# A change to a kernel

A Trainium2 kernel in raw Bass for eight cores. Each change is traced through the code before it is run; then its result is given, and at the end why.

## The inputs

From the reference program:

~~~python
kernel_name = 'mk_seq_preln_d1_jaxref_2048_46e308'
~~~

The reference program's inputs, by name, type and shape, before any split over the cores:

~~~text
L0_attn_x: float32 [4, 4096, 2048]
L0_attn_Wq: float32 [2048, 2048]
L0_attn_Wk: float32 [2048, 2048]
L0_attn_Wv: float32 [2048, 2048]
L0_attn_Wo: float32 [2048, 2048]
L0_attn_norm_w: float32 [2048]
L0_ffn_gate_w: float32 [8, 2048]
L0_ffn_w1: float32 [8, 1024, 2048]
L0_ffn_w2: float32 [8, 2048, 1024]
L0_ffn_w3: float32 [8, 1024, 2048]
L0_ffn_ws1: float32 [1024, 2048]
L0_ffn_ws2: float32 [2048, 1024]
L0_ffn_ws3: float32 [1024, 2048]
~~~

## The kernel

This version passes the check below. Parts that the changes do not touch are left out, as marked.

~~~python
from collections import deque
import numpy as np
import concourse.bass as bass
import concourse.mybir as mybir
from concourse.bass_utils import run_bass_kernel_spmd
from concourse.alu_op_type import AluOpType as OP
F32 = mybir.dt.float32
BF16 = mybir.dt.bfloat16
I32 = mybir.dt.int32
U32 = mybir.dt.uint32
AF = mybir.ActivationFunctionType
AX = mybir.AxisListType
# ... lines 13 to 17 left out
NX = 8
SLOTS = NX * CAP
# ... lines 20 to 26 left out
BLOCKS += [(e, CAP // 128, [(0, 256), (256, CAP - 256)]) for e in range(NX)]
# ... lines 28 to 45 left out
AUSE = [ABUF[:_a].count(ABUF[_a]) for _a in range(24)]
MIXES = ((), (0,), (1, 2), (3,), (4, 5), (6,), (7, 8), (9,))
QH = [(0, 0), (1, 0), (0, 1), (1, 1), (0, 2), (1, 2), (2, 0), (2, 1), (2, 2), (3, 0), (3, 1), (3, 2),
      (4, 0), (4, 1), (0, 3), (4, 2)]
for _h in range(3, H):
    QH += [(1, _h), (2, _h), (3, _h)] + ([(0, _h + 1)] if _h + 1 < H else []) + [(4, _h)]
NG = len(QH)
SLOT = {qh: g for g, qh in enumerate(QH)}
NT = [4 if q else 3 for q, h in QH]
NS = [4 if q in (1, 2, 3) else 3 for q, h in QH]
ON, PH, TC = [], [], []
_at = {}
_on = _tc = 0
for _g, (_q, _h) in enumerate(QH):
    PH.append(_at.get(_h))
    TC.append(_tc)
    _tc += NS[_g]
# ... lines 63 to 69 stand in the diff
for _g in range(15, NG):
# ... lines 71 to 77 stand in the diff
WVUSE = ((1, 3, 5, 7), (0, 2, 4, 6))
# ... lines 79 to 85 stand in the diff
CPY = {}
for _j in range(24):
# ... lines 88 to 94 stand in the diff
COPIES = [("wo", i) for i in range(16)] + sorted(CPY, key=CPY.get)
COPY_AT = {g: [] for g in range(NG)}
for _i, _c in enumerate(COPIES):
    COPY_AT[COPY0 + _i * (SLOT[2, 15] - COPY0) // len(COPIES)].append(_c)
LATE = ((1, 2), (3, 4), (6,))
def t_count(g, n):
    return TC[g] + n + 1
def own(g):
# ... lines 103 to 108 stand in the diff
    units = VAT.get(g, ())
    return units[len(v_first(g)):]
def ln_index(q, i):
    return i if q == 0 else 3 + (q - 1) * 4 + i
def ln_tile(L):
    return (0, L) if L < 3 else (1 + (L - 3) // 4, (L - 3) % 4)
class Kernel:
    def __init__(self):
        nc = self.nc = bass.Bass("TRN2", target_bir_lowering=False)
        din = lambda n, s: nc.dram_tensor(n, s, F32, kind="ExternalInput").ap()
        self.x_own = din("x_own", [TOK, D])
        self.x_pre = din("x_pre", [PRE, D])
        self.wq_t = din("wq_t", [H, 128, D])
# ... lines 122 to 137 left out
        at = lambda n, s, dt, o: nc.alloc_sbuf_tensor_at(n, s, dt, offset=SB0 + o)
# ... lines 139 to 149 left out
        self.wq = [at("wq%d" % i, [128, D], BF16, 179200 + 4096 * i) for i in range(2)] + [self.wq3]
# ... lines 151 to 155 left out
        self.th = at("th", [128, 512], BF16, o)
# ... lines 157 to 160 left out
        self.kT = at("kT", [128, 512], BF16, o + 10368)
# ... lines 162 to 182 left out
        self.lg = at("lg", [128, 8], F32, o + 3872)
        self.mx = at("mx", [128, 8], F32, o + 3904)
        self.ix = at("ix", [128, 8], U32, o + 3936)
        self.ex = at("ex", [128, 8], F32, o + 3968)
        self.rt = at("rt", [128, 16], F32, o + 4000)
        self.m12 = at("m12", [128, 2, 8], F32, o + 4064)
        self.mr = at("mr", [128, 2, 8], F32, o + 4128)
        self.sel = at("sel", [128, 8], BF16, o + 4192)
        self.cnt = at("cnt", [128, 8], F32, o + 4224)
        self.r8 = at("r8", [128, 8], F32, o + 4256)
        self.idx = at("idx", [128, 16, 2], I32, o + 4288)
        self.wts = at("wts", [128, 16, 2], F32, o + 4416)
        self.cov = at("cov", [128, 16, 8], F32, o + 4544)
        self.flag = at("flag", [128, 8], I32, o + 5056)
        self.Gs = at("Gs", [128, 2, 4], F32, o + 5216)
        self.rows = at("rows", [128, 8], I32, o + 5376)
        self.wide = at("wide", [128, 8], I32, o + 5408)
        self.mvp = at("mvp", [128, NX1, 4], F32, o + 5440)
        self.rcol = at("rcol", [128, 32], F32, o + 5248)
        self.g0 = [at("g0_%d" % i, [128, 8, 512], BF16, p) for i, p in enumerate((114688, 122880))]
        self.xg = [at("xg%d" % i, [128, 16, CAP], BF16, 20480 * i) for i in range(2)]
        self.xst = [at("xst%d" % i, [128, D], BF16, 40960 + 4096 * i) for i in range(5)]
        self.gb = at("gb", [128, 8, CAP], BF16, 114688)
        self.eos = [at("eos%d" % i, [128, D], BF16, p) for i, p in enumerate((124928, 131072))]
        self.sil = [at("sil%d" % i, [128, 512], BF16, o + 1024 + 1024 * i) for i in range(2)]
        self.s3x = [at("s3x%d" % i, [128, 4, D], BF16, p) for i, p in enumerate((0, 40960))]
        self.g3 = [at("g3_%d" % i, [128, 8, 512], BF16, p) for i, p in enumerate((20480, 28672))]
        gg = [at("gg%d" % i, [128, D], BF16, p)
              for i, p in enumerate((16384, 36864, 57344, 114688, 118784, 61440))]
        self.gg = [gg[0:2], gg[2:4], gg[4:6]]
        self.acc = [self.y1[0], self.y1[1]]
# ... lines 214 to 223 left out
        self.ps = nc.alloc_psum_tensor("ps", [128, 8, 512], F32)
# ... lines 225 to 255 left out
        self.t_k = sem("t_k")
# ... lines 257 to 265 left out
        self.a_kT = sem("a_kT")
# ... lines 267 to 269 left out
        self.a_sq = sem("a_sq")
        self.v_mask = sem("v_mask")
# ... lines 272 to 277 left out
        self.v_qt = sem("v_qt")
        self.v_T = sem("v_T")
# ... lines 280 to 322 left out
        self.banks = deque([(0, None), (1, None), (2, None)])
        self.bank = {}
# ... lines 325 to 331 left out
    def tiles(self, t, nt):
        return self.part(t, 0, [[128, nt], [64, 2], [1, 64]])
    def pbf(self, b):
        return self.ps[:, b, :].bitcast(BF16)
    def take(self, t, key, freed):
        b, cond = self.banks.popleft()
        if cond:
            t.wait_ge(cond[0], cond[1])
        self.banks.append((b, freed))
        self.bank[key] = b
        return b
    def pe_ln(self, t, L):
        q, i = ln_tile(L)
        t.wait_ge(self.v_xn1, L + 1)
        for hf in range(2):
            b = self.take(t, ("ln", L, hf), (self.a_ln, 2 * L + hf + 1))
            for k in range(8):
                ins = t.transpose(self.pbf(b)[:, k * 128:(k + 1) * 128],
                                  self.xp[L % NSTG][:, (8 * hf + k) * 128:(8 * hf + k + 1) * 128],
                                  self.iden[:, :])
            ins.then_inc(self.t_ln, 1)
    def x_of(self, q):
        return self.xT[q - 1] if q else self.xpT
    def pe_k(self, t, g):
        q, h = QH[g]
        w = 512 if q else PRE
        t.wait_ge(self.d_wk[WBUF[h]], 16 * WUSE[h])
        t.wait_ge(self.a_ln, 2 * (ln_index(q, 3 if q else 2) + 1))
        b = self.take(t, ("k", g), (self.a_th1, g + 1))
        for k in range(16):
# ... lines 362 to 377 stand in the diff
        n = VN[u]
        m = 1 if (q, a) == (0, 1) else 2
        w, c = WVBUF[j], WVUSE[WVBUF[j]].index(j)
        t.wait_ge(self.a_ln, 2 * (ln_index(q, 2 * a + m - 1) + 1))
        b = self.take(t, ("v", n), (self.a_v, n + 1))
        for i in range(m):
            r = (2 * a + i) * 128
            for k in range(16):
                if i == 0 and k % 8 == 0:
                    t.wait_ge(self.d_wv[w][k // 8], 16 * (c + 1))
                ins = t.matmul(self.ps[:, b, i * 256:(i + 1) * 256], self.x_of(q)[:, k, r:r + 128],
                               self.wv[w][:, k * 256:(k + 1) * 256], start=(k == 0), stop=(k == 15))
        ins.then_inc(self.t_v, 1)
# ... lines 391 to 394 left out
    def pe_wo(self, t, n, dg, f0=0, f1=16):
        if f0 == 0:
            t.wait_ge(self.a_sq, own(SLOT[n // 4 + 1, 15]))
            self.take(t, ("wo", n, dg), (self.v_y1, 4 * n + dg + 1))
        b = self.bank["wo", n, dg]
# ... lines 400 to 408 left out
    def pe_x2(self, t, n, take):
        t.wait_ge(self.v_xn2, n + 1)
        for hf in range(2):
            b = take(t, ("x2", n, hf), (self.a_x2, 2 * n + hf + 1))
            for k in range(8):
                ins = t.transpose(self.pbf(b)[:, k * 128:(k + 1) * 128],
# ... lines 415 to 417 left out
    def pe_gate(self, t, n, take):
        t.wait_ge(self.a_x2, 2 * n + 2)
        b = take(t, ("gate", n), (self.v_lg, n + 1))
# ... lines 421 to 424 left out
    def pe_rank(self, t, n, take):
        t.wait_ge(self.v_sel, n + 1)
        b = take(t, ("rank", n), (self.v_cnt, n + 1))
# ... lines 428 to 430 left out
    def pe_left(self, t, step, take):
        if step == 1:
            self.pe_gate(t, 14, take)
        elif step == 2:
            self.pe_x2(t, 15, take)
        elif step == 3:
            self.pe_rank(t, 14, take)
            self.pe_gate(t, 15, take)
        elif step == 6:
            self.pe_rank(t, 15, take)
    def pe_ss(self, t, g):
        q, h = QH[g]
        t.wait_ge(self.a_sq, own(g))
        if own(g) == 64:
            t.wait_ge(self.a_rc, 1)
        for i in range(4):
            c = 4 * (q - 1) + i
            ins = t.matmul(self.ps[:, 7, c:c + 1], self.sq[:, i * 128:(i + 1) * 128], self.ones[:, 0:1],
                           start=(own(g) == 1 and i == 0), stop=(h == 15), skip_group_check=True)
# ... lines 450 to 459 stand in the diff
        t.wait_ge(self.v_qt, own(g))
        if own(g) > 1:
            t.wait_ge(self.v_mask, own(g) - 1)
        for i in range(4):
            c = i * 128
            ins = t.matmul(self.ps[:, 3, c:c + 128], self.kd[:, c:c + 128],
                           self.qt[own(g) % 2][:, c:c + 128], start=True, stop=True)
        ins.then_inc(self.t_sc, 1)
    def pe_u(self, t, g):
        q, h = QH[g]
        t.wait_ge(self.a_kT, g + 1)
        t.wait_ge(self.a_v, VN[h // 2, q, 1] + 1)
        if g:
            t.wait_ge(self.v_T, TC[g])
        for i in range(NS[g]):
            ins = t.matmul(self.ps[:, 5, i * 128:(i + 1) * 128], self.kT[:, i * 128:(i + 1) * 128],
                           self.v_tile(g, i), start=True, stop=True)
        ins.then_inc(self.t_u, 1)
    def pe_o(self, t, g):
        t.wait_ge(self.v_mask, own(g))
        t.wait_ge(self.a_sp, 4 * own(g))
        if own(g) > 1:
            t.wait_ge(self.a_sq, own(g) - 1)
        for i in range(4):
            c = i * 128
            t.matmul(self.ps[:, 6, c:c + 128], self.v_tile(g, i), self.scb[:, c:c + 128],
                     start=True, stop=False)
            ins = t.matmul(self.ps[:, 6, c:c + 128], self.Sp[:, c:c + 128],
                           self.qt[own(g) % 2][:, c:c + 128], start=False, stop=True)
# ... lines 489 to 507 stand in the diff
                self.pe_wo(t, 0, 0, 0, 12)
            if before:
                self.pe_o(t, g - 1)
            for u in v_first(g):
# ... lines 512 to 540 stand in the diff
                if (n, dg) == (0, 3):
                    self.pe_o(t, NG - 1)
                if (n, dg) == (1, 0):
                    self.pe_ss(t, NG - 1)
                if n == 0 and dg == 0:
                    t.wait_ge(self.d_cst, 32)
                if dg == 0 and n >= 2:
                    self.pe_gate(t, n - 2, self.take)
                if dg == 3 and n >= 2:
                    self.pe_rank(t, n - 2, self.take)
                if dg == 3 and n >= 1:
                    self.pe_x2(t, n - 1, self.take)
        self.pe_ffn(t)
        t.wait_ge(self.v_flag, 1)
        r = t.value_load(self.flag[0:1, 0:1])
        with t.If(r > CAP):
            self.pe_general(t)
    def pe_xg(self, t, e):
        for j in range(5):
            n = 5 * e + j
            t.wait_ge(self.d_xst[j], 16 * (e + 1))
            for hf in range(2):
                b = self.take(t, ("xg", n, hf), (self.v_xg if hf else self.a_xg, n + 1))
                for k in range(8):
                    ins = t.transpose(self.pbf(b)[:, k * 128:(k + 1) * 128],
                                      self.xst[j][:, (8 * hf + k) * 128:(8 * hf + k + 1) * 128],
                                      self.iden[:, :])
            ins.then_inc(self.t_xg, 1)
    def pe_ffn(self, t):
        self.banks.appendleft((7, (self.a_rc, 2)))
        for b in range(NB):
# ... lines 572 to 589 stand in the diff
                    self.pe_fifth(t, b, False)
    def pe_hidden(self, t, b, splits):
        if 0 < b < NB - 1:
            t.wait_ge(self.a_xg, 5 * b)
            t.wait_ge(self.v_xg, 5 * b)
        for ic in range(8):
            for wh in range(2):
                c = 24 * b + 2 * ic + wh
                t.wait_ge(self.d_wr[c % NRING], 16 * (c // NRING + 1))
                for s, (off, w) in enumerate(splits):
                    n = HN[b, ic, s]
                    if b == 0 and ic == 0 and wh == 0:
# ... lines 602 to 604 left out
                    bk = self.take(t, (wh, b, ic, s), (self.v_g, n) if wh else (self.a_sil, n))
# ... lines 606 to 608 left out
                    for k in range(16):
                        if b == 0:
                            rhs = self.s0x[s][:, :, k * 128:(k + 1) * 128]
                        elif b < NB - 1:
# ... lines 613 to 618 left out
            if b == 0 and ic < 3:
                for step in LATE[ic]:
                    self.pe_left(t, step, self.take)
# ... lines 622 to 638 left out
    def pe_y(self, t, b, tt, dg):
# ... lines 640 to 642 left out
        elif b < NB - 1:
# ... lines 644 to 647 left out
        bk = self.take(t, ("y", b, tt, dg), freed)
# ... lines 649 to 657 left out
    def pe_fifth(self, t, b, some):
        for dg in range(4):
# ... lines 660 to 663 left out
            bk = self.take(t, ("y", b, 4, dg), (self.v_eo, m) if dg % 2 else (self.a_eo, m))
# ... lines 665 to 667 left out
    def pe_general(self, t):
        ps = self.ps
        t.wait_ge(self.f_go, 1)
        n = 0
        for e in range(NX):
# ... lines 673 to 697 left out
    def act_ln(self, a, L):
        q, i = ln_tile(L)
        for hf in range(2):
            a.wait_ge(self.t_ln, 2 * L + hf + 1)
            b = self.bank["ln", L, hf]
            a.copy(self.x_of(q)[:, 8 * hf:8 * hf + 8, i * 128:(i + 1) * 128],
                   self.pbf(b).rearrange("p (k t) -> p k t", t=128)).then_inc(self.a_ln, 1)
    def act_rs(self, a, tiles):
        for L in tiles:
            a.wait_ge(self.v_ag1, L + 1)
            a.activation(self.mvp[:, L, 2:3], self.mvp[:, L, 1:2], AF.Ln, bias=EPS_LN).then_inc(self.a_tmp, 1)
            self.na_tmp += 1
        a.wait_ge(self.a_tmp, self.na_tmp)
        for L in tiles:
            a.activation(self.mvp[:, L, 3:4], self.mvp[:, L, 2:3], AF.Exp, scale=-0.5).then_inc(self.a_rs1, 1)
# ... lines 713 to 726 left out
    def act_v(self, a, u):
        j, q, p = u
        n = VN[u]
        m = 1 if (q, p) == (0, 1) else 2
        r = (4 * q - 1 if q else 0) + 2 * p
        if j >= 2 and q == 0:
            a.wait_ge(self.t_u, SLOT[0, 2 * j - 3] + 1)
        elif j >= 2:
            a.wait_ge(self.t_o, own(SLOT[q, 2 * j - 3]))
        a.wait_ge(self.t_v, n + 1)
        a.copy(self.v[j % 2][:, r:r + m, :],
               self.ps[:, self.bank["v", n], 0:256 * m].rearrange("p (i e) -> p i e", e=256)
               ).then_inc(self.a_v, 1)
    def act_gates(self, a, g):
        a.wait_ge(self.a_th1, g + 1)
        if g:
            a.wait_ge(self.v_scan, g)
        src = self.tiles(self.th, NT[g])
        a.activation(self.halves(self.AB, 1, 520, NT[g]), src, AF.Tanh, scale=0.25, bias=0.25)
        a.activation(self.halves(self.AB, 261, 520, NT[g]), src, AF.Exp, scale=-0.5,
                     bias=-0.5).then_inc(self.a_w, 1)
    def act_th1(self, a, g):
        w = 128 * NT[g]
        a.wait_ge(self.t_k, g + 1)
# ... lines 751 to 754 left out
        a.activation(self.th[:, 0:w], self.ps[:, self.bank["k", g], 0:w], AF.Tanh,
                     scale=0.5).then_inc(self.a_th1, 1)
    def act_ob(self, a, g):
        q, h = QH[g]
        a.wait_ge(self.t_o, own(g))
        if own(g) > 1:
            a.wait_ge(self.t_ss, own(g) - 1)
        if (q, h) == (1, 4):
            a.wait_ge(self.t_ln, 2 * NX1)
        if (q, h) == (1, 13):
            a.wait_ge(self.d_zero, 16 * (SLOTS // 128))
        if (q, h) == (1, 11):
            a.wait_ge(self.t_k, SLOT[4, 2] + 1)
        if (q, h) == (1, 12):
            a.wait_ge(self.t_q, own(SLOT[4, 2]))
        if (q, h) == (1, 14):
            a.wait_ge(self.t_v, VN[6, 4, 1] + 1)
        a.mul(self.ob[:, h, (q - 1) * 512:q * 512], self.ps[:, 6, :], self.nw[:, h:h + 1])
        a.activation(self.sq[:, :], self.ps[:, 6, :], AF.Square).then_inc(self.a_sq, 1)
    def act_x2(self, a, n):
# ... lines 775 to 777 left out
        for hf in range(2):
            a.wait_ge(self.t_x2, 2 * n + hf + 1)
            a.copy(self.x2_of(n)[:, 1024 * hf:1024 * (hf + 1)],
                   self.pbf(self.bank["x2", n, hf])).then_inc(self.a_x2, 1)
    def act_ex(self, a, n):
        a.wait_ge(self.v_mx, n + 1)
        if n:
            a.wait_ge(self.v_idx, n)
        a.activation(self.ex[:, :], self.mx[:, :], AF.Exp, bias=self.rt[:, 0:1],
                     accum_out=self.rt[:, 1:2]).then_inc(self.a_ex, 1)
    def act_kt(self, a, g):
        w = 128 * NS[g]
# ... lines 790 to 796 stand in the diff
        a.wait_ge(self.v_T, t_count(PH[g], NS[PH[g]] - 1))
        if own(g) > 1:
            a.wait_ge(self.t_o, own(g) - 1)
        for i in range(4):
            if i:
                a.wait_ge(self.v_T, t_count(g, i - 1))
            src = self.Tt[:, i - 1, :] if i else self.T[:, h % 3, :]
            a.mul(self.Sp[:, i * 128:(i + 1) * 128], src, self.Gs[:, g % 2, i:i + 1]).then_inc(self.a_sp, 1)
# ... lines 805 to 834 stand in the diff
            before = g > 0 and QH[g - 1][0] > 0
            tiles = LN_AT.get(g - 1, ())
            if g + 1 < NG:
# ... lines 838 to 869 stand in the diff
                self.act_rs(a, LN_AT[g])
        self.act_rcol(a, 0, 12, 63)
        self.act_ob(a, NG - 1)
        self.act_rcol(a, 12, 16, 64)
        for n in range(1, 16):
            self.act_rs2(a, n - 1)
            if n >= 2:
                self.act_ex(a, n - 2)
            self.act_x2(a, n - 1)
        self.act_rs2(a, 15)
        self.act_ffn(a)
        a.wait_ge(self.v_flag, 1)
        r = a.value_load(self.flag[0:1, 0:1])
        with a.If(r > CAP):
            a.wait_ge(self.f_go, 1)
            for n in range(8 * 4 * NX):
# ... lines 886 to 889 left out
    def act_ffn(self, a):
        for b, (e, nt, splits) in enumerate(BLOCKS):
            for ic in range(8):
                for s, (off, w) in enumerate(splits):
# ... lines 894 to 897 left out
                    a.activation(self.sil[n % 2][:, 0:w], self.ps[:, self.bank[0, b, ic, s], 0:w],
# ... lines 899 to 903 left out
            if b < NX:
                for j in range(5):
                    n = 5 * b + j
                    a.wait_ge(self.t_xg, n + 1)
                    a.copy(self.xg[b % 2][:, 0:8, j * 128:(j + 1) * 128],
                           self.pbf(self.bank["xg", n, 0]).rearrange("p (k t) -> p k t", t=128)
                           ).then_inc(self.a_xg, 1)
            if 0 < b < NB - 1:
                for tt in range(nt):
# ... lines 913 to 915 left out
                    for dg in (0, 2):
                        a.wait_ge(self.t_y, YN[b, tt, dg])
                        a.copy(self.eos[m % 2][:, dg * 512:(dg + 1) * 512],
                               self.ps[:, self.bank["y", b, tt, dg], :]).then_inc(self.a_eo, 1)
    def dve_stats(self, v, L):
        v.wait_ge(self.d_xp[L % NSTG], 16 * (L // NSTG + 1))
        if L:
            v.wait_ge(self.v_ag1, L)
        for j in range(4):
            ins = v.bn_stats(self.st1[:, 6 * j:6 * j + 6], self.xp[L % NSTG][:, 512 * j:512 * (j + 1)])
        ins.then_inc(self.v_tmp, 1)
        self.nv_tmp += 1
        v.wait_ge(self.v_tmp, self.nv_tmp)
        v.bn_aggr(self.mvp[:, L, 0:2], self.st1[:, :]).then_inc(self.v_ag1, 1)
    def dve_norm(self, v, L):
        v.wait_ge(self.a_rs1, L + 1)
        src = self.xp[L % NSTG]
        v.tensor_scalar(src[:, :], src[:, :], self.mvp[:, L, 0:1], self.mvp[:, L, 3:4],
                        OP.subtract, OP.mult).then_inc(self.v_xn1, 1)
# ... lines 935 to 940 left out
    def dve_chain(self, v, g):
        nt = NT[g]
        v.wait_ge(self.v_f2, g + 1)
        if g and own(g - 1):
            v.wait_ge(self.v_qt, own(g - 1))
# ... lines 946 to 953 left out
        v.tensor_tensor(self.tiles(self.kd, nt), self.halves(self.FW, 0, 781, nt),
# ... lines 955 to 968 left out
        ins = v.scalar_tensor_tensor(Gt[:, 1:nt], end[:, 0:nt - 1], BACK, first[:, 1:nt], OP.mult, OP.mult)
# ... lines 970 to 975 left out
    def dve_mask(self, v, g):
# ... lines 977 to 981 left out
        v.tensor_tensor(self.scb[:, :].rearrange("p (i t) -> p i t", t=128),
                        self.ps[:, 3, :].rearrange("p (i t) -> p i t", t=128), mk,
                        OP.mult).then_inc(self.v_mask, 1)
    def dve_state(self, v, g):
# ... lines 986 to 989 left out
        if q:
            v.wait_ge(self.v_T, t_count(PH[g], NS[PH[g]] - 1))
        if g and own(g - 1):
            v.wait_ge(self.a_sp, 4 * own(g - 1))
        for i in range(n):
            if i:
                v.wait_ge(self.v_T, t_count(g, i - 1))
            last = i == n - 1 and q < 4
            if last and q:
                v.wait_ge(self.a_sp, 4 * (own(g) - 1) + 1)
            src = self.Tt[:, i - 1, :] if i else self.T[:, h % 3, :]
            dst = self.T[:, h % 3, :] if last else self.Tt[:, i, :]
            if q or i:
                v.scalar_tensor_tensor(dst, src, self.G[:, g % 2, i:i + 1],
                                       self.ps[:, 5, i * 128:(i + 1) * 128],
                                       OP.mult, OP.add).then_inc(self.v_T, 1)
# ... lines 1006 to 1012 stand in the diff
        v.wait_ge(self.v_qq, own(g))
        v.wait_ge(self.v_scan, g + 1)
        if own(g) > 2:
            v.wait_ge(self.t_o, own(g) - 2)
        v.tensor_tensor(self.tiles(self.qt[own(g) % 2], 4), self.ps[:, b, :].rearrange(
            "p (i s t) -> p i s t", s=2, t=64), self.halves(self.FW, 260, 261, 4),
            OP.mult).then_inc(self.v_qt, 1)
    def dve_norm2(self, v, n):
        v.wait_ge(self.a_rs2, n + 1)
        if n >= 3:
            v.wait_ge(self.d_sc[n % 3], 32 * (n // 3))
            v.wait_ge(self.t_x2, 2 * (n - 2))
        v.tensor_scalar(self.xn2[n % 3][:, :], self.y1[n % 2][:, :], self.mv2[:, 0:1], self.mv2[:, 3:4],
                        OP.subtract, OP.mult).then_inc(self.v_xn2, 1)
    def dve_lg(self, v, n):
# ... lines 1028 to 1030 left out
        v.tensor_copy(self.lg[:, :], self.ps[:, self.bank["gate", n], 0:8]).then_inc(self.v_lg, 1)
# ... lines 1032 to 1052 left out
    def dve_rank(self, v, n):
        b = self.bank["rank", n]
# ... lines 1055 to 1057 left out
        v.tensor_tensor(self.r8[:, :], self.ps[:, b, 0:8], self.cnt[:, :], OP.add).then_inc(self.v_tmp, 1)
        self.nv_tmp += 1
        v.wait_ge(self.v_tmp, self.nv_tmp)
        v.tensor_tensor(self.cnt[:, :], self.ps[:, b, 8:16], self.cnt[:, :], OP.add).then_inc(self.v_cnt, 1)
    def dve_place(self, v, n):
# ... lines 1063 to 1078 left out
        v.wait_ge(self.v_tmp, self.nv_tmp)
        v.tensor_tensor(rt[:, 14:16], rt[:, 10:12], rt[:, 6:8], OP.mult)
        v.scalar_tensor_tensor(self.idx[:, n, :], rt[:, 6:8], FAR, rt[:, 12:14], OP.mult,
                               OP.add).then_inc(self.v_idx, 1)
        v.wait_ge(self.v_idx, n + 1)
        v.tensor_tensor(self.wts[:, n, :], rt[:, 10:12], rt[:, 14:16], OP.subtract)
        v.tensor_scalar(self.mr[:, 0, :], self.m12[:, 0, :], rt[:, 14:15], None,
                        OP.mult).then_inc(self.v_tmp, 1)
        self.nv_tmp += 1
        v.wait_ge(self.v_tmp, self.nv_tmp)
        ins = v.scalar_tensor_tensor(self.cov[:, n, :], self.m12[:, 1, :], rt[:, 15:16], self.mr[:, 0, :],
                                     OP.mult, OP.add)
        if n == 15:
            ins.then_inc(self.v_tmp, 1)
            self.nv_tmp += 1
            v.wait_ge(self.v_tmp, self.nv_tmp)
            v.tensor_copy(self.rows[:, :], self.cnt[:, :])
            v.tensor_scalar(self.r8[:, :], self.cnt[:, :], 256.0, float(NARROW), OP.subtract,
                            OP.max).then_inc(self.v_tmp, 1)
            self.nv_tmp += 1
            v.wait_ge(self.v_tmp, self.nv_tmp)
            v.tensor_scalar(self.wide[:, :], self.r8[:, :], float(CAP - 256), None, OP.min)
            v.reduce_max(self.flag[:, 0:1], self.cnt[:, :], axis=AX.X).then_inc(self.v_flag, 1)
    def dve_left(self, v, step):
        if step in (1, 4):
            self.dve_pick(v, 14 + step // 4)
        elif step in (3, 6):
            self.dve_place(v, 13 + step // 3)
    def dve_wo(self, v):
        v.wait_ge(self.a_rc, 1)
        for n in range(16):
            y = self.y1[n % 2]
# ... lines 1111 to 1113 left out
            for dg in range(4):
# ... lines 1115 to 1117 left out
                v.scalar_tensor_tensor(y[:, sl], self.ps[:, self.bank["wo", n, dg], :],
# ... lines 1119 to 1145 left out
        v.tensor_scalar(self.mask[0:64, 0:64], self.xrow[0:64, 0:64], 0.0, BACK, OP.is_ge, OP.mult)
        v.tensor_scalar(self.mask[64:128, 64:128], self.xrow[64:128, 64:128], 0.0, BACK,
                        OP.is_le, OP.mult).then_inc(self.v_cst, 1)
    def dve_clear(self, v):
        v.memset(self.ones[:, :], 1.0)
        v.memset(self.rst[:, :], 0.0)
        v.memset(self.AB[:, :], 0.0).then_inc(self.v_tmp, 1)
        self.nv_tmp += 1
        v.wait_ge(self.v_tmp, self.nv_tmp)
        v.memset(self.part(self.rst, 0, [[65, 16]]), SMALL)
        v.memset(self.cnt[:, :], 0.0).then_inc(self.v_cst, 1)
    def dve_program(self, v):
        self.nv_tmp = 0
# ... lines 1159 to 1181 stand in the diff
            after = g + 1 < NG and QH[g + 1][0] > 0
            if g + 1 < NG:
                self.dve_gates(v, g + 1)
            for L in LN_AT.get(g, ()):
                self.dve_stats(v, L)
            if q:
                self.dve_mask(v, g)
            self.dve_state(v, g)
            if g + 1 < NG:
                self.dve_chain(v, g + 1)
                if after:
                    self.dve_q(v, g + 1)
                self.dve_G(v, g + 1)
            for L in LN_AT.get(g, ()):
                self.dve_norm(v, L)
# ... lines 1197 to 1199 left out
        r = v.value_load(self.flag[0:1, 0:1])
        with v.If(r > CAP):
# ... lines 1202 to 1214 left out
    def dve_ffn(self, v):
        for b, (e, nt, splits) in enumerate(BLOCKS):
            for ic in range(8):
                for s, (off, w) in enumerate(splits):
# ... lines 1219 to 1223 left out
                    v.tensor_tensor(dst, self.sil[n % 2][:, 0:w], self.ps[:, self.bank[1, b, ic, s], 0:w],
# ... lines 1225 to 1235 left out
            if b < NX:
                for j in range(5):
                    n = 5 * b + j
                    v.wait_ge(self.t_xg, n + 1)
                    v.tensor_copy(self.xg[b % 2][:, 8:16, j * 128:(j + 1) * 128],
                                  self.pbf(self.bank["xg", n, 1]).rearrange("p (k t) -> p k t", t=128)
                                  ).then_inc(self.v_xg, 1)
            if b == 0:
                for tt in range(nt):
                    y = self.acc[ABUF[tt]]
                    v.wait_ge(self.d_acc[ABUF[tt]], 16 * (AUSE[tt] + 1))
                    for dg in range(4):
                        sl = slice(dg * 512, (dg + 1) * 512)
                        v.wait_ge(self.t_y, YN[b, tt, dg])
                        v.tensor_tensor(y[:, sl], self.ps[:, self.bank["y", b, tt, dg], :], y[:, sl],
                                        OP.add).then_inc(self.v_z, 1)
            elif b < NB - 1:
                for tt in range(nt):
# ... lines 1254 to 1256 left out
                    for dg in (1, 3):
                        v.wait_ge(self.t_y, YN[b, tt, dg])
                        v.tensor_copy(self.eos[m % 2][:, dg * 512:(dg + 1) * 512],
                                      self.ps[:, self.bank["y", b, tt, dg], :]).then_inc(self.v_eo, 1)
            else:
                for tt in range(nt):
# ... lines 1263 to 1267 left out
                    for dg in range(4):
                        sl = slice(dg * 512, (dg + 1) * 512)
                        v.wait_ge(self.t_y, YN[b, tt, dg])
                        v.tensor_tensor(y[:, sl], self.ps[:, self.bank["y", b, tt, dg], :], y[:, sl],
                                        OP.add).then_inc(self.v_cmb, 1)
    def dve_general(self, v):
        v.wait_ge(self.f_go, 1)
        n = 0
        for e in range(NX):
# ... lines 1277 to 1294 left out
    def pool_wk(self, p, h):
        if h >= 3:
            p.wait_ge(self.t_k, SLOT[4, WPREV[h]] + 1)
        p.dma_start(self.wk[WBUF[h]][:, :], self.wk_t[h, :, :]).then_inc(self.d_wk[WBUF[h]], 16)
    def pool_wq(self, p, h):
        if h >= 3:
            p.wait_ge(self.t_q, own(SLOT[4, WPREV[h]]))
        p.dma_start(self.wq[WBUF[h]][:, :], self.wq_t[h, :, :]).then_inc(self.d_wq[WBUF[h]], 16)
    def pool_wv(self, p, j):
        w = WVBUF[j]
        c = WVUSE[w].index(j)
        if c:
            p.wait_ge(self.t_v, VN[WVUSE[w][c - 1], 4, 1] + 1)
        for hf in range(2):
            p.dma_start(self.wv[w][:, 2048 * hf:2048 * (hf + 1)],
                        self.wv_t[j, :, 2048 * hf:2048 * (hf + 1)]).then_inc(self.d_wv[w][hf], 16)
    def pool_x(self, p, L):
        if L >= NSTG:
            p.wait_ge(self.t_ln, 2 * (L - NSTG) + 2)
        src = self.x_pre[L * 128:(L + 1) * 128, :] if L < 3 else self.x_own[(L - 3) * 128:(L - 2) * 128, :]
        p.dma_start(self.xp[L % NSTG][:, :], src).then_inc(self.d_xp[L % NSTG], 16)
    def pool_copy(self, p, c):
        if c[0] == "wo":
            p.dma_start(self.wob[c[1], :, :], self.wo_t[c[1], :, :]).then_inc(self.d_cp, 16)
        else:
            p.dma_start(self.wcb[CPY[c], :, :], self.w_block(c[0], c[1])).then_inc(self.d_cp, 16)
# ... lines 1321 to 1344 left out
    def pool_chunk(self, p, c):
# ... lines 1346 to 1350 left out
        elif c == 2:
            p.wait_ge(self.t_wo, 64)
        elif c == 14:
# ... lines 1354 to 1356 left out
        elif c == 16:
            p.wait_ge(self.d_x2, 16 * 16)
            p.wait_ge(self.t_gate, 16)
        elif c >= NRING:
            o, i = (c - NRING) // 24, (c - NRING) % 24
            if i < 16:
                p.wait_ge(self.t_u3, HN[o, i // 2, len(BLOCKS[o][2]) - 1])
            else:
                p.wait_ge(self.t_y, YN[o, BLOCKS[o][1] - 1, 3])
        src = self.wcb[CPY[e, j], :, :] if (e, j) in CPY else self.w_block(e, j)
        p.dma_start(self.wr[c % NRING][:, :], src).then_inc(self.d_wr[c % NRING], 16)
    def pool_program(self, p):
        self.limit = p.to_reg(SLOTS - 1)
        p.iota(self.xrow[:, :], [[-1, 128]], channel_multiplier=1,
# ... lines 1371 to 1406 stand in the diff
            self.pool_scatter(p, n)
        for c in range(2, 14):
            self.pool_chunk(p, c)
        self.pool_scatter(p, 14)
        self.pool_scatter(p, 15)
        for c in range(14, 24 * NB):
            if c == 24 * NB - 6:
                for T in range(3):
                    self.pool_gather(p, T)
            if c == 24 * NB - 2:
                self.pool_gather(p, 3)
            self.pool_chunk(p, c)
# ... lines 1419 to 1421 left out
        r = p.value_load(self.flag[0:1, 0:1])
        with p.If(r > CAP):
            p.wait_ge(self.f_go, 1)
            n = 0
            for e in range(NX):
# ... lines 1427 to 1438 left out
    def sp_x(self, s, n):
        if n == 0:
            s.wait_ge(self.t_u, SLOT[4, 13] + 1)
            s.wait_ge(self.t_o, own(SLOT[4, 13]))
        elif n == 1:
# ... lines 1444 to 1448 left out
    def sp_wo(self, s, i):
        s.wait_ge(self.t_k, SLOT[i + 1, 15] + 1)
        s.wait_ge(self.t_q, own(SLOT[i + 1, 15]))
# ... lines 1452 to 1460 left out
    def sp_acc(self, s, a):
# ... lines 1462 to 1465 left out
        elif b < 2:
            s.wait_ge(self.d_y1[b], 16 * 8)
            s.wait_ge(self.v_xn2, 15 + b)
        elif b < 6:
# ... lines 1470 to 1504 left out
    def sp_program(self, s):
        s.wait_ge(self.v_cst, 3)
        for i in range(SLOTS // 128):
            s.wait_ge(self.t_k, 5 + i // 4)
# ... lines 1509 to 1535 left out
        for e in range(NX):
            if 1 <= e < NX - 1:
# ... lines 1538 to 1564 left out
        for i in range(9):
            s.wait_ge(self.d_out[i], 16 * ABUF.count(i))
        s.wait_ge(self.d_out[9], 64)
        s.wait_ge(self.v_flag, 1)
        r = s.value_load(self.flag[0:1, 0:1])
        with s.If(r > CAP):
# ... lines 1571 to 1573 left out
            for e in range(NX):
# ... lines 1575 to 1623 left out
def make_in_maps(inp):
# ... lines 1625 to 1627 left out
    for core in range(8):
        b, half = core // 2, core % 2
        m = dict(w)
        m["x_own"] = _rows(x[b, half * TOK:(half + 1) * TOK, :])
        pre = x[b, TOK - PRE:TOK, :] if half else np.zeros((PRE, D), np.float32)
        m["x_pre"] = _rows(pre)
        maps.append(m)
    return maps
def kernel(**inp):
# ... lines 1637 to 1640 left out
    for core in range(8):
        b, half = core // 2, core % 2
# ... lines 1643 to 1645 left out
        out[b, half * TOK:(half + 1) * TOK, :] = t.reshape(TOK, D)
    return out
~~~

## The check

Each version is built for the chip and then run in the instruction-level simulator with its race detector on. The run must end, and the outputs must be finite and agree with the reference within bounds. A version can fail by a data race, a semaphore race, a deadlock, NaN or inf, wrong values, a read of memory that it has not written, or a refusal by the build. The simulator fills memory that was never written with NaN and refuses most reads of bytes that still belong to an earlier tile.

## Change 1, to the kernel above

~~~diff
--- before.py
+++ after.py
@@ -63,7 +63,7 @@
     _on += 1 if _q else 0
     ON.append(_on)
     _at[_h] = _g
-VAT = {1: [(0, 1, 0), (0, 1, 1)], 2: [(1, 0, 0), (1, 0, 1)], 3: [(1, 1, 0), (1, 1, 1)],
+VAT = {0: [(0, 0, 0), (0, 0, 1)], 1: [(0, 1, 0), (0, 1, 1)], 2: [(1, 0, 0), (1, 0, 1)], 3: [(1, 1, 0), (1, 1, 1)],
        5: [(0, 2, 0), (0, 2, 1)], 6: [(1, 2, 0)], 7: [(1, 2, 1)], 8: [(0, 3, 0), (0, 3, 1)],
        9: [(1, 3, 0)], 10: [(1, 3, 1)], 11: [(0, 4, 0), (0, 4, 1)], 12: [(1, 4, 0)], 13: [(1, 4, 1)]}
 _rest = [(j, b, a) for j in range(2, 8) for b in range(5) for a in range(2)]
@@ -71,7 +71,7 @@
     if QH[_g][0] and _rest:
         _n = 2 if _g + 1 < NG and QH[_g + 1][0] == 0 else 1
         VAT[_g], _rest = _rest[:_n], _rest[_n:]
-VU = [(0, 0, 0), (0, 0, 1)] + [u for g in sorted(VAT) for u in VAT[g]]
+VU = [u for g in sorted(VAT) for u in VAT[g]]
 VN = {u: i for i, u in enumerate(VU)}
 VSLOT = {u: g for g in VAT for u in VAT[g]}
 NV = len(VU)
@@ -79,7 +79,7 @@
 WVBUF = {j: b for b in range(2) for j in WVUSE[b]}
 NX1 = 19
 NSTG = 7
-LN_AT = {0: (7,), 1: (8,), 2: (9,), 3: (10,), 4: (11, 12), 5: (13,), 6: (14,), 7: (15,), 8: (16,), 9: (17, 18)}
+LN_AT = {0: (7,), 1: (8,), 2: (9, 10), 3: (11,), 4: (12, 13), 5: (14,), 6: (15,), 7: (16,), 8: (17,), 9: (18,)}
 WBUF = [h if h < 3 else (h - 3) % 2 for h in range(H)]
 WUSE = [1 if h < 3 else (h - 3) // 2 + 2 for h in range(H)]
 WPREV = [h - 3 if h < 5 else h - 2 for h in range(H)]
@@ -88,7 +88,7 @@
     CPY[8, _j] = len(CPY)
 NSH = len(CPY)
 for _e in range(NX):
-    for _j in range(1, 24, 4):
+    for _j in (1, 3, 6, 9, 11, 14, 17, 19, 22):
         CPY[_e, _j] = len(CPY)
 NCP = len(CPY)
 COPY0 = 14
@@ -103,6 +103,8 @@
     return ON[g]
 def v_first(g):
     units = VAT.get(g, ())
+    if g == 0:
+        return ()
     alone = len(units) == 1 and g + 1 < NG and QH[g + 1][0] == 0
     return () if alone else units[0:1]
 def v_second(g):
@@ -362,16 +364,16 @@
             ins = t.matmul(self.ps[:, b, 0:w], self.wk[WBUF[h]][:, k * 128:(k + 1) * 128],
                            self.x_of(q)[:, k, 0:w], start=(k == 0), stop=(k == 15))
         ins.then_inc(self.t_k, 1)
-    def pe_q(self, t, g, half):
+    def pe_q(self, t, g, k0, k1):
         q, h = QH[g]
-        if half == 0:
+        if k0 == 0:
             t.wait_ge(self.d_wq[WBUF[h]], 16 * WUSE[h])
-            self.take(t, ("q", g), (self.v_qt, own(g)))
-        b = self.bank["q", g]
-        for k in range(8 * half, 8 * half + 8):
-            ins = t.matmul(self.ps[:, b, :], self.wq[WBUF[h]][:, k * 128:(k + 1) * 128],
+            if own(g) > 1:
+                t.wait_ge(self.v_qt, own(g) - 1)
+        for k in range(k0, k1):
+            ins = t.matmul(self.ps[:, 4, :], self.wq[WBUF[h]][:, k * 128:(k + 1) * 128],
                            self.x_of(q)[:, k, :], start=(k == 0), stop=(k == 15))
-        if half:
+        if k1 == 16:
             ins.then_inc(self.t_q, 1)
     def pe_v(self, t, u):
         j, q, a = u
@@ -450,10 +452,9 @@
         ins.then_inc(self.t_ss, 1)
     def pe_kt(self, t, g):
         t.wait_ge(self.v_kd, g + 1)
-        if g:
-            t.wait_ge(self.a_kT, g)
+        b = self.take(t, ("kT", g), (self.a_kT, g + 1))
         for i in range(NS[g]):
-            ins = t.transpose(self.pbf(4)[:, i * 128:(i + 1) * 128],
+            ins = t.transpose(self.pbf(b)[:, i * 128:(i + 1) * 128],
                               self.kd[:, i * 128:(i + 1) * 128], self.iden[:, :])
         ins.then_inc(self.t_kT, 1)
     def pe_sc(self, t, g):
@@ -489,19 +490,15 @@
         ins.then_inc(self.t_o, 1)
     def pe_program(self, t):
         t.wait_ge(self.v_cst, 1)
-        for L in range(3):
+        for L in range(7):
             self.pe_ln(t, L)
         self.pe_k(t, 0)
-        self.pe_v(t, VU[0])
-        self.pe_v(t, VU[1])
-        for L in range(3, 7):
-            self.pe_ln(t, L)
         for g in range(NG):
             q = QH[g][0]
             after = g + 1 < NG and QH[g + 1][0] > 0
             before = g > 0 and QH[g - 1][0] > 0
-            units = VAT.get(g, ())
             tiles = LN_AT.get(g - 1, ())
+            early = after and not v_first(g)
             if g + 1 < NG:
                 self.pe_k(t, g + 1)
             else:
@@ -512,29 +509,38 @@
                 self.pe_v(t, u)
             for L in tiles[0:1]:
                 self.pe_ln(t, L)
+            if early:
+                self.pe_q(t, g + 1, 0, 8)
+            if g == 0:
+                self.pe_q(t, 1, 8, 16)
+                self.pe_v(t, VU[0])
             self.pe_kt(t, g)
-            if after:
-                self.pe_q(t, g + 1, 0)
+            if after and not early:
+                self.pe_q(t, g + 1, 0, 8)
             if g == NG - 1:
                 self.pe_wo(t, 0, 1, 0, 12)
             if q:
                 self.pe_sc(t, g)
-            if not after:
+            if g == 0:
+                self.pe_v(t, VU[1])
+            elif early:
+                self.pe_q(t, g + 1, 8, 12)
+            elif not after:
                 for u in v_second(g):
                     self.pe_v(t, u)
             self.pe_u(t, g)
-            if after:
-                self.pe_q(t, g + 1, 1)
+            if g and after:
+                self.pe_q(t, g + 1, 12 if early else 8, 16)
             if before:
                 self.pe_ss(t, g - 1)
             for L in tiles[1:2]:
                 self.pe_ln(t, L)
-            if after:
+            if g and after:
                 for u in v_second(g):
                     self.pe_v(t, u)
         self.pe_wo(t, 0, 2, 0, 12)
         self.banks.extendleft([(6, (self.a_sq, 64)), (5, (self.v_T, t_count(NG - 1, 2))),
-                               (4, (self.a_kT, NG)), (3, (self.v_mask, 64))])
+                               (4, (self.v_qt, 64)), (3, (self.v_mask, 64))])
         for n in range(16):
             for dg in range(4):
                 self.pe_wo(t, n, dg, 12 if n == 0 and dg < 3 else 0)
@@ -572,18 +578,19 @@
             self.pe_hidden(t, b, BLOCKS[b][2])
             if b == 0:
                 t.wait_ge(self.v_flag, 1)
-                count = [t.value_load(self.rows[0:1, e:e + 1]) for e in range(NX)]
+                count = []
                 one = t.to_reg(1)
                 self.cols = [t.shape_register(e) for e in range(NX)]
                 for e in range(NX):
                     width = t.value_load(self.wide[0:1, e:e + 1], min_val=NARROW, max_val=CAP - 256)
+                    count.append(width)
                     t.move_shape([self.cols[e]], [[(one, width), (one, one), (one, one), (one, one)]])
             if b < NX:
                 self.pe_xg(t, b)
             self.pe_down(t, b)
             if 0 < b < NB - 1:
                 banks = deque(self.banks)
-                with t.If(count[b - 1] > 512):
+                with t.If(count[b - 1] > 256):
                     self.pe_fifth(t, b, True)
                 self.banks = banks
                 with t.Else():
@@ -790,7 +797,7 @@
         a.wait_ge(self.t_kT, g + 1)
         if g:
             a.wait_ge(self.t_u, g)
-        a.copy(self.kT[:, 0:w], self.pbf(4)[:, 0:w]).then_inc(self.a_kT, 1)
+        a.copy(self.kT[:, 0:w], self.pbf(self.bank["kT", g])[:, 0:w]).then_inc(self.a_kT, 1)
     def act_sp(self, a, g):
         h = QH[g][1]
         a.wait_ge(self.v_Gs, own(g))
@@ -805,30 +812,20 @@
     def act_thq(self, a, g):
         a.wait_ge(self.t_q, own(g))
         a.wait_ge(self.a_w, g + 1)
-        a.activation(self.th[:, :], self.ps[:, self.bank["q", g], :], AF.Tanh,
+        a.activation(self.th[:, :], self.ps[:, 4, :], AF.Tanh,
                      scale=0.5).then_inc(self.a_thq, 1)
     def act_program(self, a):
         self.na_tmp = 0
         a.wait_ge(self.v_cst, 1)
         self.act_rs(a, (0,))
         self.act_rs(a, (1,))
-        self.act_ln(a, 0)
-        self.act_rs(a, (2,))
-        self.act_ln(a, 1)
-        self.act_ln(a, 2)
+        for L in range(7):
+            self.act_ln(a, L)
+            if L + 2 < 7:
+                self.act_rs(a, (L + 2,))
         self.act_th1(a, 0)
         a.wait_ge(self.v_cst, 2)
         self.act_gates(a, 0)
-        self.act_v(a, VU[0])
-        self.act_v(a, VU[1])
-        self.act_rs(a, (3,))
-        self.act_rs(a, (4,))
-        self.act_ln(a, 3)
-        self.act_rs(a, (5,))
-        self.act_ln(a, 4)
-        self.act_rs(a, (6,))
-        self.act_ln(a, 5)
-        self.act_ln(a, 6)
         for g in range(NG):
             q = QH[g][0]
             after = g + 1 < NG and QH[g + 1][0] > 0
@@ -838,32 +835,28 @@
                 self.act_th1(a, g + 1)
             if g == 2:
                 a.wait_ge(self.d_cst, 32)
-            if v_first(g) or tiles:
-                if g + 1 < NG:
-                    self.act_gates(a, g + 1)
-                if before:
-                    self.act_ob(a, g - 1)
-                for u in v_first(g):
-                    self.act_v(a, u)
-                for L in tiles[0:1]:
-                    self.act_ln(a, L)
-                self.act_kt(a, g)
-            else:
-                self.act_kt(a, g)
-                if g + 1 < NG:
-                    self.act_gates(a, g + 1)
-                if before:
-                    self.act_ob(a, g - 1)
-            if not after:
-                for u in v_second(g):
+            if g + 1 < NG:
+                self.act_gates(a, g + 1)
+            if g == 0:
+                self.act_thq(a, 1)
+                self.act_v(a, VU[0])
+            if before:
+                self.act_ob(a, g - 1)
+            for u in v_first(g):
+                self.act_v(a, u)
+            for L in tiles[0:1]:
+                self.act_ln(a, L)
+            self.act_kt(a, g)
+            if g == 0 or not after:
+                for u in VU[1:2] if g == 0 else v_second(g):
                     self.act_v(a, u)
             if q:
                 self.act_sp(a, g)
-            if after:
+            if g and after:
                 self.act_thq(a, g + 1)
             for L in tiles[1:2]:
                 self.act_ln(a, L)
-            if after:
+            if g and after:
                 for u in v_second(g):
                     self.act_v(a, u)
             if g in LN_AT:
@@ -1006,7 +999,7 @@
             else:
                 v.tensor_copy(dst, self.ps[:, 5, 0:128]).then_inc(self.v_T, 1)
     def dve_q(self, v, g):
-        b = self.bank["q", g]
+        b = 4
         v.wait_ge(self.a_thq, own(g))
         v.scalar_tensor_tensor(self.ps[:, b, :], self.th[:, :], 1.0, self.ps[:, b, :],
                                OP.add, OP.mult).then_inc(self.v_qq, 1)
@@ -1159,23 +1152,14 @@
         self.dve_consts(v)
         self.dve_clear(v)
         self.dve_stats(v, 0)
-        self.dve_stats(v, 1)
-        self.dve_norm(v, 0)
-        self.dve_stats(v, 2)
-        self.dve_norm(v, 1)
-        self.dve_norm(v, 2)
+        for L in range(6):
+            self.dve_stats(v, L + 1)
+            self.dve_norm(v, L)
+        self.dve_norm(v, 6)
         v.wait_ge(self.v_cst, 2)
         self.dve_gates(v, 0)
         self.dve_chain(v, 0)
         self.dve_G(v, 0)
-        self.dve_stats(v, 3)
-        self.dve_stats(v, 4)
-        self.dve_norm(v, 3)
-        self.dve_stats(v, 5)
-        self.dve_norm(v, 4)
-        self.dve_stats(v, 6)
-        self.dve_norm(v, 5)
-        self.dve_norm(v, 6)
         v.memset(self.zt[:, :], 0.0).then_inc(self.v_cst, 1)
         for g in range(NG):
             q = QH[g][0]
@@ -1371,36 +1355,37 @@
                allow_small_or_imprecise_dtypes=True).then_inc(self.p_iota, 1)
         p.iota(self.iota8[:, :], [[1, 8]], channel_multiplier=0,
                allow_small_or_imprecise_dtypes=True).then_inc(self.p_iota, 1)
-        for L in range(3):
+        for L in range(7):
             self.pool_x(p, L)
         self.pool_wk(p, 0)
+        self.pool_wq(p, 0)
         self.pool_wv(p, 0)
-        for L in range(3, 7):
-            self.pool_x(p, L)
-        self.pool_wq(p, 0)
+        self.pool_x(p, 7)
         self.pool_wk(p, 1)
+        self.pool_x(p, 8)
+        self.pool_wv(p, 1)
         self.pool_wq(p, 1)
         p.dma_start(self.nw[:, :], self.nw_t[:, :]).then_inc(self.d_cst, 16)
         p.dma_start(self.gw[:, :], self.gw_t[:, :]).then_inc(self.d_cst, 16)
-        self.pool_x(p, 7)
-        self.pool_x(p, 8)
-        self.pool_wv(p, 1)
+        self.pool_x(p, 9)
+        self.pool_x(p, 10)
         self.pool_wk(p, 2)
+        self.pool_x(p, 11)
         self.pool_wq(p, 2)
-        for L in range(9, NX1):
+        for L in range(12, NX1):
             self.pool_x(p, L)
         for g, (q, h) in enumerate(QH):
+            for c in COPY_AT[g]:
+                p.wait_ge(self.t_k, g + 1)
+                self.pool_copy(p, c)
             for nh in range(3, H):
-                if SLOT[4, WPREV[nh]] == g:
+                if SLOT[4, WPREV[nh]] == g + 1:
                     self.pool_wk(p, nh)
                     self.pool_wq(p, nh)
             for j in range(2, 8):
                 w = WVUSE[WVBUF[j]]
                 if VSLOT[w[w.index(j) - 1], 4, 1] == g:
                     self.pool_wv(p, j)
-            for c in COPY_AT[g]:
-                p.wait_ge(self.t_k, g + 1)
-                self.pool_copy(p, c)
         self.pool_chunk(p, 0)
         self.pool_chunk(p, 1)
         for n in range(14):
~~~

### Trace

1. Inventory, in diff order.
- `VAT[0]` holds (0,0,0),(0,0,1). `VU` is built from `VAT`, and `VSLOT` gains slot 0.
- `LN_AT` moves tiles 10 to 18. `CPY` takes 9 blocks per expert instead of 6. `v_first(0)` is empty.
- `pe_q` takes k0,k1 and uses fixed PSUM bank 4 under `v_qt`. `pe_kt` takes a rotating bank freed by `a_kT`.
- `pe_program`: seven LN tiles first, early q pieces, slot 0 special, seed (4, v_qt 64).
- `pe_ffn`: `count` comes from `wide`, threshold 256.
- ACT: `act_kt` and `act_thq` banks, new prologue, gates and ob before kt.
- DVE: `dve_q` bank 4, new prologue.
- Pool: new load order, copies before weight prefetch, prefetch one slot sooner.

2. `VAT`/`VU`. `sorted(VAT)` starts at 0, so `VU` begins (0,0,0),(0,0,1) as before and `VN` is unchanged. The Pool loop looks up `VSLOT[..., 4, 1]` only, for example (0,4,1) at 11. Closed.

3. `LN_AT` deadlines. `pe_k(6)` for (2,0) is issued at g=5 and waits `a_ln` ≥ 2·(10+1)=22. Tile 10 is transposed at g=3 (`LN_AT[2]`). `pe_k(9)` at g=8 needs tile 14, done at g=6. `pe_k(12)` at g=11 needs tile 18, done at g=10. Staging: `pool_x(14)` waits `t_ln` ≥ 16, tile 7, at PE g=1, while DVE wants tile 14 at g=5. `pool_x(18)` waits `t_ln` ≥ 24, tile 11, at g=4, needed at g=9. No circle.

4. Prologue. DVE: stats 0, then (stats L+1, norm L), then norm 6. ACT: rs 0, rs 1, then (ln L, rs L+2). Can ACT ln(0) block norm(0)? norm(0) waits `a_rs1` ≥ 1, already given. rs(2) waits `v_ag1` ≥ 3, from stats 2, which sits after norm 0. Middle: norm(4) needs `a_rs1` ≥ 5, from rs(4) after ln(2), which needs norm(2). Last: rs(6) after ln(4), then norm(6). Closed.

5. `CPY`: 24 + 8·9 = 96 entries, 112 copies with wo, largest j is 22 < 24. The first 16 copies stay wo and only get earlier. The waits on `d_cp` and the size of `wcb` are in lines left out, so nothing is concluded from them.

6. Bank 4 for q. Does new q data overwrite q still being read? `pe_q(g+1)` waits `v_qt` ≥ own(g+1)-1. The previous `dve_q` increments `v_qt` on its last read of bank 4, and that instruction follows `v_qq`, which follows `a_thq`, so ACT's read is covered too. Can the early wait deadlock? At g=4 (no VAT entry, QH[5]=(1,2)), `v_qt` ≥ own(4)=2 comes from `dve_q(3)` in DVE iteration 2, whose inputs PE issued in iteration 2 or before. Closed. `pe_q(1)` has no `a_ln` wait of its own, but `pe_k(1)` ahead of it on PE waits `a_ln` ≥ 14, all seven tiles.

7. ACT order. At g=0: th1(1), gates(1), thq(1), v0, kt(0), v1. PE issues k(1), q(1) complete, v0, kt(0), v1, u(0), the same order. gates(1) waits `v_scan` ≥ 1, from the DVE work before the loop. For later g, gates(g+1) and ob(g-1) before kt(g) need `v_scan` g+1 and `t_o` of g-1. `pe_o(g-1)` is issued ahead of `pe_kt(g)`, and neither depends on kt(g). Closed.

8. Rotation at the start, three banks. Takes: ln6.0, ln6.1, k0, k1, v0, kT0, v1, k2, v2, ln7.0, ln7.1, kT1. kT0 waits `a_th1` ≥ 1, v1 waits `a_th1` ≥ 2, k2 waits `a_v` ≥ 1, v2 waits `a_kT` ≥ 1, kT1 waits `a_v` ≥ 3. Each is met by an ACT instruction whose producer PE issued earlier. A middle trip k, v, kT whose previous trip also takes k, v, kT likewise waits on that trip's k, v, kT. Closed there.

9. Rotation at the last slot, g = NG-1 = 79, (4,15). Call the deque front A, B, C. Here `g + 1 < NG` is false, so no `pe_k`, and `VAT` has run out well before. Takes in issue order:
- `self.pe_wo(t, 0, 0, 0, 12)` in the else branch: A, appended with freed (`v_y1`, 1).
- `self.pe_kt(t, g)` now runs `self.take(t, ("kT", g), (self.a_kT, g + 1))`: B.
- `self.pe_wo(t, 0, 1, 0, 12)`: C, freed (`v_y1`, 2).
- after the loop `self.pe_wo(t, 0, 2, 0, 12)`: A again, with `t.wait_ge(v_y1, 1)`.
Banks 3 to 6 join by `extendleft` only after this last call. In the old code kT had bank 4 of its own, so the three wo groups used exactly A, B, C.

10. Can `v_y1` reach 1 at that point? It is the release of wo(0,0), given by `dve_wo`, which reads `self.ps[:, self.bank["wo", n, dg], :]`. That group has had only f 0 to 11. Its f 12 to 15 come from `self.pe_wo(t, n, dg, 12 if n == 0 and dg < 3 else 0)`, after the blocked call on the same PE stream. The `t_wo` lines themselves are left out. `p.wait_ge(self.t_wo, 64)` with 16·4 output groups fits one increment per group, at its finish. An increment at the 12th piece would instead let DVE consume an incomplete sum. So PE waits for DVE, DVE waits for `t_wo` of a group that PE finishes later. The circle holds on every schedule.

11. Could another take in between shift the rotation? At g=79 `tiles` is empty, `v_first` and `v_second` are empty, and `pe_sc`, `pe_u`, `pe_ss`, `pe_o` use fixed banks 3, 5, 7, 6. `after` is false, so no q. Four takes on three banks stands.

12. `wide`: min(max(cnt-256, NARROW), 384) with CAP=640 (five 128-row tiles per expert). `> 256` equals cnt > 512 when NARROW ≤ 256; NARROW's value is left out. `wide` is written before `v_flag`, as the existing width loads require. The seed (4, `v_qt` 64) covers the last reader of bank 4.

13. Pool prefetch: at g=11 `pool_wk(3)` waits `t_k` ≥ 13, the same guard as before, and PE issues k(12) at its g=11. `pool_wq(3)` waits q of slot 12, also issued at g=11. PE needs wk(3) only for k(14), at g=13. Closed.

14. Weighing. The early slots, the LN timetable and bank 4 for q hold. The fourth take in the last slot gives a PE wait on `v_y1` that only a later PE instruction can lead to. It is certain and is the first fault met; the forecast is a deadlock before the output projection.

Verdict before the run: it deadlocks (chance of passing: 4 in 100).

### Result

The version deadlocked.

~~~text
DeadlockException: Deadlock detected!
simulate(): machine quiescent with 5 timeline(s) still parked — deadlock:
  Core 0: PE waits for DVE, DVE waits for PE.
  The program has branches, so an instruction said to be still to come may never run.
  Core 0: PE is stuck at I-8373 (EventSemaphore, just before kernel.py:405): v_y1 (Sem222) is 0 and must be >= 1. DVE I-38864 (TensorScalarPtr, kernel.py:1111) would add 1, but comes 1 instruction after I-38863, where DVE is stuck; 63 more instructions would add to it.
  Core 0: DVE is stuck at I-38863 (EventSemaphore, just before kernel.py:1111): t_wo (Sem213) is 0 and must be >= 1. PE I-8393 (Matmult, kernel.py:405) would add 1, but comes 20 instructions after I-8373, where PE is stuck; 63 more instructions would add to it.
  Core 0: PL is stuck at I-42773 (EventSemaphore, just before kernel.py:1351): t_o (Sem195) is 63 and must be >= 64. PE I-8437 (Matmult, kernel.py:488) would add 1, but comes 64 instructions after I-8373, where PE is stuck.
  Core 0: SP is stuck at I-44545 (EventSemaphore, just before kernel.py:1442): v_y1 (Sem222) is 0 and must be >= 4. DVE I-38864 (TensorScalarPtr, kernel.py:1111) would add 1, but comes 1 instruction after I-38863, where DVE is stuck; 63 more instructions would add to it.
  Core 0: ACT is stuck at I-34215 (EventSemaphore, just before kernel.py:779): t_o (Sem195) is 63 and must be >= 64. PE I-8437 (Matmult, kernel.py:488) would add 1, but comes 64 instructions after I-8373, where PE is stuck.
~~~

## Trying a fix

Steps 9 and 10 found it: PE's I-8373 wants v_y1 ≥ 1, and DVE's I-38863 wants t_wo ≥ 1 from PE's later I-8393. A repair needs a fourth bank for `pe_wo(t, 0, 2, 0, 12)`; seeding banks 3 to 6 first supplies it and keeps kT rotating.

~~~diff
--- before.py
+++ after.py
@@ -539,7 +539,7 @@
                 for u in v_second(g):
                     self.pe_v(t, u)
-        self.pe_wo(t, 0, 2, 0, 12)
         self.banks.extendleft([(6, (self.a_sq, 64)), (5, (self.v_T, t_count(NG - 1, 2))),
                                (4, (self.v_qt, 64)), (3, (self.v_mask, 64))])
+        self.pe_wo(t, 0, 2, 0, 12)
         for n in range(16):
             for dg in range(4):
~~~

wo(0,2) takes bank 3 after `v_mask` 64, whose scores PE has issued. wo(0,3), wo(1,0) and wo(1,1) take 4, 5 and 6; `a_sq` 64 follows `pe_o(NG - 1)`, issued after wo(0,3). wo(1,2) waits `v_y1` 1, by then reachable, and from x2(0) on each take waits seven wo-phase takes back, as before. Left to chance are the `d_cp` counts with 96 copies and the fifth-tile branch on `wide`, neither reached before. Chance of passing: 83 in 100.

The patched version passed the check.

The run confirms the cycle is gone; the patched version was not run on a chip. The patch cures it. It gives up the start of wo(0,2) without a wait on the last mask. A fourth bank is not the only repair, as the try has it: finishing wo(0,0) before the fourth take would also break the cycle (not run). In the forecast, "`d_cp` counts with 96 copies" is short: `COPIES` has 112 entries, 96 from `CPY`. "neither reached before" guesses, for `d_cp`, at left-out lines, and guesses wrong: in the deadlocked run SP, stuck before line 1442, was already past its wait on `d_cp`.

## Why change 1 failed

`take` pops the oldest bank and waits for the release stored with it, and an engine's stream cannot pass its own wait. The first rule stands in the code, and the message shows the second, with PE parked ahead of I-8393. No take may therefore come back to the bank of a group left open at f = 12 before the PE instruction that finishes the group. Before the change the kT transpose used fixed bank 4 (`self.pbf(4)`), so the three partial groups had three banks. A chip would hang too (not run), since the waits are real semaphore waits.

The trace in hindsight. Steps 9 and 10 decided the case, and they hold. Step 10 rested on left-out `t_wo` lines; the message settles that doubt, since it places the increment in a PE instruction after the stuck one.

One slip, in step 1: "`LN_AT` moves tiles 10 to 18". Tiles 12 (entry 4) and 18 (entry 9) stay where they were; 10, 11 and 13 to 17 move one entry earlier. The deadlines in step 3 use the new table, so nothing follows from the slip. Another is in step 5: "largest j is 22" holds for the experts' new blocks, while the entries `CPY[8, _j]` reach 23, still below 24. Step 13's "PE needs wk(3) only for k(14)" holds for the first use; slots 16, 17, 18 and 20 read it later.

Step 12 inferred CAP = 640 from the five 128-row tiles per expert and left NARROW ≤ 256 as an open condition, since its value is left out. The patched version keeps that threshold, and the check accepted it. It also keeps bank 4 for q, the LN timetable and the earlier prefetch.

To carry over. When a tile moves from a fixed PSUM bank into a rotation, count the takes at the ends of the loop, where partial accumulation groups stay open. A take must not come back to a bank whose release needs a later instruction of the same engine.
